# A change to a kernel

A Trainium2 kernel in raw Bass. Each change is traced through the code before it is run; then its result is given, and at the end why.

## The inputs

From the reference program:

~~~python
kernel_name = 'mk_decoder_preln_d4_seqx_r8_1f1ff6'
~~~

The reference program's inputs, by name, type and shape:

~~~text
x: float32 [8, 256, 128]
ctx_1024: float32 [8, 512, 128]
mask_BxSxS2_ik1: int32 [8, 256, 512]
mask_SxS2_ik0: int32 [256, 512]
L0_attn_wq: float32 [128, 1024]
L0_attn_wk_down: float32 [128, 64]
L0_attn_wv_down: float32 [128, 64]
L0_attn_wk_up: float32 [32, 128]
L0_attn_wv_up: float32 [32, 128]
L0_attn_wo: float32 [1024, 128]
L0_xattn_w_q: float32 [128, 128]
L0_xattn_w_k: float32 [128, 128]
L0_xattn_w_v: float32 [128, 128]
L0_xattn_w_o: float32 [128, 128]
L0_ffn_gate_w: float32 [16, 128]
L0_ffn_w1: float32 [16, 128, 512]
L0_ffn_w2: float32 [16, 512, 128]
L1_attn_Wq: float32 [8, 128, 16]
L1_attn_bq: float32 [8, 16]
L1_attn_Wk: float32 [8, 128, 16]
L1_attn_bk: float32 [8, 16]
L1_attn_Wv: float32 [8, 128, 16]
L1_attn_bv: float32 [8, 16]
L1_attn_Wc2q: float32 [8, 16, 8]
L1_attn_bc2q: float32 [8, 8]
L1_attn_Wo: float32 [128, 128]
L1_attn_bo: float32 [128]
L1_attn_g1: float32 [128]
L1_attn_beta1: float32 [128]
L1_attn_g2: float32 [128]
L1_attn_beta2: float32 [128]
L1_attn_W1: float32 [128, 512]
L1_attn_b1: float32 [512]
L1_attn_Wm: float32 [512, 8]
L1_attn_bm: float32 [8]
L1_attn_Wqo: float32 [8, 512]
L1_attn_bqo: float32 [512]
L1_attn_W2: float32 [512, 128]
L1_attn_b2: float32 [128]
L1_xattn_Wq: float32 [128, 128]
L1_xattn_bq: float32 [128]
L1_xattn_Wk: float32 [128, 128]
L1_xattn_bk: float32 [128]
L1_xattn_Wv: float32 [128, 128]
L1_xattn_bv: float32 [128]
L1_xattn_Wo: float32 [128, 128]
L1_xattn_bo: float32 [128]
L1_ffn_gate_query: float32 [16, 128]
L1_ffn_log_temp: float32 []
L1_ffn_w1: float32 [16, 128, 512]
L1_ffn_b1: float32 [16, 512]
L1_ffn_w2: float32 [16, 512, 128]
L1_ffn_b2: float32 [16, 128]
L2_attn_Wq: float32 [128, 1024]
L2_attn_Wkv: float32 [128, 512]
L2_attn_Wo: float32 [1024, 128]
L2_attn_bo: float32 [128]
L2_xattn_Wq: float32 [128, 128]
L2_xattn_bq: float32 [128]
L2_xattn_Wk: float32 [128, 128]
L2_xattn_bk: float32 [128]
L2_xattn_Wv: float32 [128, 128]
L2_xattn_bv: float32 [128]
L2_ffn_gate_w: float32 [8, 128]
L2_ffn_expert_gate: float32 [8, 352, 128]
L2_ffn_expert_up: float32 [8, 352, 128]
L2_ffn_expert_down: float32 [8, 128, 352]
L2_ffn_shared_gate: float32 [352, 128]
L2_ffn_shared_up: float32 [352, 128]
L2_ffn_shared_down: float32 [128, 352]
L3_attn_Wa: float32 [3072, 128]
L3_attn_Wout_w: float32 [128, 1024]
L3_attn_Wout_b: float32 [128]
L3_xattn_Wq: float32 [128, 128]
L3_xattn_bq: float32 [128]
L3_xattn_Wk: float32 [128, 128]
L3_xattn_bk: float32 [128]
L3_xattn_Wv: float32 [128, 128]
L3_xattn_bv: float32 [128]
L3_xattn_Wo: float32 [128, 128]
L3_xattn_bo: float32 [128]
L3_ffn_router_w: float32 [32, 128]
L3_ffn_router_b: float32 [32]
L3_ffn_weights1: float32 [32, 128, 32]
L3_ffn_bias1: float32 [32, 32]
L3_ffn_weights2: float32 [32, 32, 128]
L3_ffn_bias2: float32 [32, 128]
~~~

## The kernel

This version passes the check below. Parts that the changes do not touch are left out, as marked.

~~~python
import concourse.bass as bass
from concourse import mybir
from concourse.alu_op_type import AluOpType as ALU
from contextlib import ExitStack
import numpy as np
F32 = mybir.dt.float32
BF16 = mybir.dt.bfloat16
I32 = mybir.dt.int32
U32 = mybir.dt.uint32
ACT = mybir.ActivationFunctionType
AX = mybir.AxisListType.X
P = 128
B = 8
S = 256
QT = S // P
NT = B * QT
KX = 512
EPS = 1e-5
QUARTER = 4
MAX_ROW = 72
STACK = MAX_ROW + 3
M_LATER = 2
M1_AT = 1
RING = 8
BANK = 512
MASKED_FINITE = -1e9
MASKED = -1e30
class Step:
    def __init__(self, sem, per_pass):
        self.sem, self.per_pass = sem, per_pass
    def after(self, b, k):
        return b * self.per_pass + (k + 1)
def wait_step(eng, step, b, k):
    eng.wait_ge(step.sem, step.after(b, k))
class Semaphores:
    def __init__(self, nc, ctx, prefix):
        self.nc, self.ctx, self.prefix, self.used, self.steps = nc, ctx, prefix, [], []
    def __call__(self, name):
        self.used.append(self.ctx.enter_context(self.nc.semaphore(self.prefix + name)))
        return self.used[-1]
    def step(self, name, per_pass):
        self.steps.append(Step(self(name), per_pass))
        return self.steps[-1]
    def start(self, eng):
        for step in self.steps:
            eng.sem_inc(step.sem, 1)
# ... lines 47 to 56 left out
            def _(sp):
                for first, end in runs:
                    sp.sem_clear(range(first, end))
def attention(nc, x_sb, const, w, cfg):
# ... lines 61 to 70 left out
    nkt = nkeys // P
    vcols = cfg["vcols"]
    small = hd < 32
    gh = 4 if small else hpc
    groups = H // gh
# ... lines 76 to 83 left out
    last_unit = lambda g: ((g + 1) * gh - 1) // hpu
    with ExitStack() as ctx:
        sb = lambda n, s, d=F32: ctx.enter_context(nc.sbuf_tensor(cfg["name"] + n, s, d))
        ps = lambda n, s, d=F32: ctx.enter_context(nc.psum_tensor(cfg["name"] + n, s, d))
        sem = Semaphores(nc, ctx, cfg["name"])
# ... lines 89 to 123 left out
        def source(par):
            return sources[:, par if small else 0, :] if cross else xT[:]
        if small:
# ... lines 127 to 129 left out
            q_dram = nc.dram_tensor(cfg["name"] + "q_dram", [5, P, S], BF16)
            k_dram = nc.dram_tensor(cfg["name"] + "k_dram", [3, P, nkeys], BF16)
            m_dram = nc.dram_tensor(cfg["name"] + "m_dram", [2, 3, H, S], BF16)
            one_rows = nc.dram_tensor(cfg["name"] + "one_rows", [H * nkeys], BF16)
# ... lines 134 to 148 left out
            headsT = sb("headsT", [P, S])
# ... lines 150 to 191 left out
        took = {(who, st): sem.step(f"{who}_took_{st}_", max(1, sum(i[2] == who and stage[n] == st for n, i in enumerate(items))))
                for who in ("act", "dve") for st in range(5)}
        def item(kind, which=0):
            return [n for n, i in enumerate(items) if i[0] == kind][which]
        def made(eng, b, n):
            wait_step(eng, full[stage[n]], b, sum(stage[m] == stage[n] for m in range(n + 1)))
        def taken(eng, b, n):
            key = (items[n][2], stage[n])
            wait_step(eng, took[key], b, sum((items[m][2], stage[m]) == key for m in range(n + 1)))
        def took_sem(n):
            return took[items[n][2], stage[n]].sem
# ... lines 203 to 220 left out
        exp_done = sem.step("exp_done", units)
        pv_done = sem.step("pv_done", groups)
# ... lines 223 to 227 left out
        o_done = sem.step("o_done", groups)
# ... lines 229 to 241 left out
        mask_made = sem("mask_made")
        def outputs(g, par):
            if small:
                return ps_o[:, 0, 1:2] if g == groups else ps_o[:, 0, g % 2:g % 2 + 1]
            return ps_o[:, (par * (groups + 1) + g) % 2]
        def two_back(eng, step, b):
            if not (isinstance(b, int) and b == 0):
                wait_step(eng, step, b - 1, 0)
        def order_by_parts():
            front = [("ln", 0), ("ln_rest", 0)]
            for n, it in enumerate(items):
                if it[0] == "m":
                    front.append(("negate", it[1]))
                front.append(("item", n))
            m_first = front.index(("item", item("m")))
            if halves == 2:
                front.remove(("item", item("m", 1)))
                front.insert(m_first + M_LATER, front.pop(m_first))
            rear, g, unread = [], 0, []
            for u in range(units + 4):
                if u < units:
                    rear.append(("scores", u))
                if u == 1:
                    rear.append(("project", 0))
                if u == 2:
                    rear.append(("add", 0))
                rear += [("outputs", k) for k in unread]
                unread = []
                while g < groups and last_unit(g) + 2 <= u:
                    rear.append(("values", g))
                    unread.append(g)
                    g += 1
            both = []
            for i, (kind, k) in enumerate(rear):
                both.append((kind, k, -1 if kind in ("project", "add") else 0))
                if halves == 2 and i == M1_AT:
                    both.append(("item", item("m", 1), 0))
                places = max(1, len(rear) * 9 // 10)
                both += [(f[0], f[1], 1) for j, f in enumerate(front) if min(j * places // len(front), len(rear) - 1) == i]
            return both
        def order_by_slots():
            after_scores = {0: [("negate", 1, 0), ("ln", 0, 2)], 2: [("outputs", 3, -1)], 6: [("outputs", 0, 0)],
                            8: [("negate", 0, 1)], 10: [("outputs", 1, 0)], 14: [("outputs", 2, 0)]}
            between = {1: [("item", item("m", 1), 0)], 2: [("item", item("q8"), 2)], 3: [("item", item("k"), 2)],
                       4: [("item", item("norm", 0), -1)], 5: [("item", item("norm", 1), -1)],
                       6: [("item", item("headsT"), -1)], 7: [("project", 0, -1)], 9: [("item", item("m", 0), 1)]}
            at_end = {0: [("ln_rest", 0, 2), ("stack", 3, 1)], 1: [("item", item("x"), 2), ("values", 3, -1)],
                      2: [("item", item("v"), 1)], 3: [("split", 0, 2)], 5: [("values", 0, 0)], 7: [("add", 0, -1)],
                      9: [("values", 1, 0)], 10: [("stack", 0, 2)], 11: [("stack", 1, 2)], 12: [("stack", 2, 2)],
                      13: [("values", 2, 0)]}
            first = {a: n for n, (kind, a, who) in enumerate(items) if kind == "s"}
            slots = []
            for u in range(units):
                slots.append(("scores", u, 0))
                slots += after_scores.get(u, [])
                slots.append(("item", first[u, 0], 1))
                slots += between.get(u, [])
                slots.append(("item", first[u, 1], 1))
                slots += at_end.get(u, [])
            return slots
        both = order_by_slots() if small else order_by_parts()
        furthest = 2 if small else 1
        rounds = (B - 1 - furthest) // 2
        order = [(k, off) for kind, k, off in both if kind == "item"]
        bank_of, before = {}, {}
        for pos, (n, off) in enumerate(order):
# ... lines 308 to 314 left out
        def previous(n, b):
            last_n, back = before[n]
            steps = 0
            while isinstance(b, int) and not 0 <= b - back < B:
                last_n, back = before[last_n][0], back + before[last_n][1]
                steps += 1
                if steps > 2 * len(items):
                    return None, 0
            return last_n, back
        def passes(eng, emit):
            def straight(seq):
                for kind, k, off in both:
                    if 0 <= seq + off < B:
                        emit(kind, k, seq + off, (seq + off) % 2)
            if masked and small:
                for seq in range(-furthest, B + 1):
                    straight(seq)
# ... lines 332 to 338 left out
            for seq in range(2 * rounds + 1, B + 1):
                straight(seq)
        def split(eng, name, steps, b):
            x, r, part = whole[name], rest[name], parts[name]
            zero = const["zero"][:].broadcast_to(list(x.shape))
            eng.tensor_tensor(part[:, 0, :], x[:], zero, ALU.add).then_inc(steps.sem, 1)
            wait_step(eng, steps, b, 1)
            eng.tensor_tensor(r[:], x[:], part[:, 0, :], ALU.subtract).then_inc(steps.sem, 1)
            wait_step(eng, steps, b, 2)
            eng.tensor_tensor(part[:, 1, :], r[:], zero, ALU.add).then_inc(steps.sem, 1)
            wait_step(eng, steps, b, 3)
            eng.tensor_tensor(part[:, 2, :], r[:], part[:, 1, :], ALU.subtract).then_inc(steps.sem, 1)
        with nc.Block() as block:
# ... lines 352 to 446 left out
            def _(dve):
# ... lines 448 to 457 left out
                def step(kind, k, b, par):
# ... lines 459 to 567 left out
                    if kind == "outputs" and not small:
                        g, o = k, outputs(k, par)
                        wait_step(dve, pv_done, b, g + 1)
                        dve.reciprocal(sums[:, g % 2, :], o[:, 1, :]).then_inc(sum_steps.sem, 1)
                        wait_step(dve, sum_steps, b, g + 1)
                        if g == 0:
                            wait_step(dve, y_full, b, 0)
                        dve.tensor_tensor(oT[:, g, :], o[:, 0, :], sums[:, g % 2, :], ALU.mult).then_inc(o_done.sem, 1)
                    if kind == "add":
                        wait_step(dve, y_full, b, 1)
# ... lines 578 to 588 left out
            def _(act):
                act.wait_ge(ready, n_ready)
                act.wait_ge(weights, nloads)
                def step(kind, k, b, par):
                    if kind == "item" and items[k][2] == "act":
# ... lines 594 to 597 left out
                        if kind == "x":
                            act.activation(xT[:], bank[:, 0:S], ACT.Copy).then_inc(took_sem(n), 1)
                        elif kind == "some":
                            act.activation(some_row[:], bank[:, 0:S], ACT.Copy).then_inc(took_sem(n), 1)
                        elif kind == "headsT":
                            wait_step(act, y_full, b, 0)
                            act.activation(headsT[:], bank[:, 0:S], ACT.Copy).then_inc(took_sem(n), 1)
                        elif kind == "lat":
                            act.activation(lat[:], bank[0:64, :].rearrange("p (a s) -> p a s", a=2),
                                           ACT.Copy).then_inc(took_sem(n), 1)
                        elif kind == "q8":
                            wait_step(act, q_split, b, 0)
                            if qk_bias:
                                act.activation(whole["q"][:], bank[:, 0:S], ACT.Identity, bias=b_q[:]).then_inc(
                                    took_sem(n), 1)
                            else:
                                act.activation(whole["q"][:], bank[:, 0:S], ACT.Copy).then_inc(took_sem(n), 1)
                        elif kind == "q":
                            if a == 0:
                                two_back(act, t_full, b)
# ... lines 618 to 623 left out
                            last.then_inc(took_sem(n), 1)
                        elif kind == "k":
                            if small:
                                wait_step(act, k_split, b, 0)
                            elif a == 0 and mask_each:
                                two_back(act, t_full, b)
                            k_out = whole["k"][:] if small else kT[:, par, a, :]
# ... lines 631 to 633 left out
                            else:
                                act.activation(k_out, bank[:, 0:nkeys], ACT.Copy).then_inc(took_sem(n), 1)
                        elif kind == "v":
                            if a == 0:
                                two_back(act, pv_done, b)
                            if small:
                                act.activation(v[:, par, :, :, 0:hd], bank.rearrange("p (t h d) -> p t h d", t=nkt, h=H),
                                               ACT.Copy).then_inc(took_sem(n), 1)
                            else:
                                act.activation(v[:, par].rearrange("p t c -> p (t c)")[:, a * BANK:(a + 1) * BANK], bank,
                                               ACT.Copy).then_inc(took_sem(n), 1)
                    if kind == "scores":
                        u = k
                        wait_step(act, t_full, b, u + 1)
                        if u >= 8:
                            wait_step(act, pv_done, b, ((u - 7) * hpu - 1) // gh + 1)
                        elif u == 0:
                            wait_step(act, pv_done, b, 0)
                        pt = ps_t[:, u % 2, :].rearrange("p (h c) -> p h c", h=hpu)[:, :, 0:used]
                        pr = p_ring[:, u % RING, :].rearrange("p (h c) -> p h c", h=hpu)[:, :, 0:used]
                        act.activation(pr, pt, ACT.Exp, scale=scale).then_inc(exp_done.sem, 1)
                    if kind == "outputs" and small:
                        wait_step(act, pv_done, b, k + 1)
                        if k == 0:
                            wait_step(act, full[3], b, 0)
                        act.activation(oT[:, k, :], outputs(k, par)[:, 0, :], ACT.Copy).then_inc(o_done.sem, 1)
                passes(act, step)
            @block.tensor
            def _(pe):
                pe.wait_ge(ready, n_ready)
                pe.wait_ge(weights, nloads)
                if masked and not mask_each:
                    pe.wait_ge(mask_made, 2)
                def step(kind, k, b, par):
                    if kind == "item":
                        n, it = k, items[k]
                        kind, a = it[0], it[1]
                        last_n, back = previous(n, b)
                        if last_n is not None:
                            taken(pe, b - back, last_n)
                        bank = ps_ring[:, bank_of[n], :]
                        if kind == "x":
                            wait_step(pe, ln_done, b, 3 * QT + 1)
                            for t in range(QT):
                                last = pe.transpose(bank[:, t * P:(t + 1) * P], xn[:, t, :], const["ident"][:])
                        elif kind == "some":
                            wait_step(pe, mask_steps, b, mask_steps.per_pass)
                            for t in range(QT):
                                last = pe.matmul(bank[:, t * P:(t + 1) * P], const["ones_bf"][:], some_diag[:, t, :],
                                                 start=True, stop=True)
                        elif kind == "norm":
                            wait_step(pe, o_done, b, groups)
                            for g in range(groups):
                                last = pe.transpose(bank[:, g * P:(g + 1) * P], oT[:, g, a * P:(a + 1) * P], const["ident"][:])
                        elif kind == "headsT":
                            taken(pe, b, item("norm", 1))
                            for t in range(QT):
                                last = pe.transpose(bank[:, t * P:(t + 1) * P], heads_out[:, t].rearrange("p h d -> p (h d)"),
                                                    const["ident"][:])
                        elif kind == "lat":
                            taken(pe, b, item("x"))
                            pe.matmul(bank[0:64, 0:S], w_k[:], xT[:], start=True, stop=True)
                            last = pe.matmul(bank[0:64, S:2 * S], w_v[:], xT[:], start=True, stop=True)
                        elif kind in ("q", "q8"):
                            taken(pe, b, item("x"))
                            a = a or 0
                            last = pe.matmul(bank[:, 0:S], w_q[:, a * P:(a + 1) * P], xT[:], start=True, stop=True)
                            if rope:
                                last = pe.matmul(bank[:, S:2 * S], w_qr[:, a * P:(a + 1) * P], xT[:], start=True, stop=True)
                        elif kind == "k":
                            if cross:
                                wait_step(pe, src_loaded, b, 16)
# ... lines 706 to 730 left out
                        else:
                            h, qt = a
                            if n == first_s:
# ... lines 734 to 736 left out
                                if rope:
                                    wait_step(pe, k_turned, b, 2 * nkc)
                                    wait_step(pe, qm_done, b, H)
                            if small and h % QUARTER == 0 and qt == 0:
                                wait_step(pe, stacked[h // QUARTER], b, 6 * 16)
                            queries = q_stack[0:MAX_ROW, par, h, :] if small else qm[:, par, h, :]
                            keys = k_stack[0:MAX_ROW, par, h, :] if small else kT[:, par, cfg["kchunk"](h), :]
                            for t in ([qt] if qt is not None else range(QT)):
                                seen_keys = P * (t + 1) if causal else nkeys
                                out = bank[:, 0:seen_keys] if qt is not None else bank[:, S * t:S * t + seen_keys]
                                last = pe.matmul(out, queries[:, t * P:(t + 1) * P], keys[:, 0:seen_keys], start=True,
                                                 stop=small or not masked)
                                if masked and not small:
                                    last = pe.matmul(out, const["ident_bf"][:], mask_q[:, t, :], start=False, stop=True)
                                if causal:
# ... lines 752 to 754 left out
                    if kind == "scores":
                        u = k
                        if u % (units // halves) == 0:
                            half = u // (units // halves)
                            if small and isinstance(b, int) and b == 0 and u == 0:
                                pe.wait_ge(ones_in, 6 * 16)
                            if small:
                                wait_step(pe, m_stacked[half], b, 16)
                            else:
                                taken(pe, b, item("m", half))
                        if u >= 2:
                            wait_step(pe, exp_done, b, u - 1)
                        else:
                            wait_step(pe, exp_done, b, 0)
                        for j in range(hpu):
                            h = u * hpu + j
                            for col, t, q0, nq in pieces:
                                out = ps_t[:, u % 2, j * hcols + col:j * hcols + col + nq]
                                queries = q_stack[0:STACK, par, h, :] if small else qm[:, par, h, :]
                                keys = k_stack[0:STACK, par, h, :] if small else kT[:, par, cfg["kchunk"](h), :]
                                last = pe.matmul(out, keys[:, t * P:(t + 1) * P], queries[:, q0:q0 + nq], start=True,
                                          stop=small and not masked)
                                diag = causal
                                if not small:
                                    last = pe.matmul(out, const["max_rows"][:, h, :], m_rows[:, half_of(h), par, q0:q0 + nq],
                                                     start=False, stop=not masked)
                                if masked:
                                    last = pe.matmul(out, const["ident_bf"][:], mask_k[:, par if mask_each else 0, t, q0:q0 + nq], start=False, stop=True)
                                if diag:
                                    last = pe.matmul(out[:, 0:P], const["ident_bf"][:], const["causal_k"][:], start=False,
                                                     stop=True, skip_group_check=True)
                        last.then_inc(t_full.sem, 1)
                    if kind == "values":
                        g = k
                        wait_step(pe, exp_done, b, last_unit(g) + 1)
                        if small:
                            if g == 1:
                                wait_step(pe, x_done, b, 0)
                            elif g >= 2:
                                wait_step(pe, o_done, b, g - 1)
                        elif g == 1:
                            wait_step(pe, x_done, b, 0)
                        else:
                            wait_step(pe, o_done, b, max(0, g - 1))
                        for i, (col, t, q0, nq) in enumerate(pieces):
                            for j in range(gh):
                                h = g * gh + j
                                u = h // hpu
                                c0 = (h % hpu) * hcols + col
                                prob = p_ring[:, u % RING, c0:c0 + nq]
                                if small:
                                    val, rows = v[:, par, t, h, :], slice(32 * j, 32 * j + 32)
                                else:
                                    hv = cfg["vhead"](h)
                                    val, rows = v[:, par, t, hv * hd:(hv + 1) * hd], slice(hd * j, hd * j + hd)
                                last = pe.matmul(outputs(g, par)[rows, 0, q0:q0 + nq], val, prob, start=(i == 0),
                                                 stop=(i == len(pieces) - 1), skip_group_check=True)
                        if not small:
                            for i, (col, t, q0, nq) in enumerate(pieces):
                                for j in range(gh):
                                    h = g * gh + j
                                    u = h // hpu
                                    c0 = (h % hpu) * hcols + col
                                    prob = p_ring[:, u % RING, c0:c0 + nq]
                                    last = pe.matmul(outputs(g, par)[hd * j:hd * j + hd, 1, q0:q0 + nq], const["ones"][:, 0:hd], prob,
                                                     start=(i == 0), stop=(i == len(pieces) - 1), skip_group_check=True)
                        last.then_inc(pv_done.sem, 1)
                    if kind == "project":
                        if small:
                            taken(pe, b, item("headsT"))
                            wait_step(pe, o_done, b, groups)
                        else:
                            wait_step(pe, o_done, b, groups)
                        if groups == 1:
                            wait_step(pe, x_done, b, 0)
                        for t in range(QT):
                            if small:
                                last = pe.matmul(outputs(groups, par)[:, 0, t * P:(t + 1) * P], headsT[:, t * P:(t + 1) * P],
                                                 w_o[:, 0, :], start=True, stop=True)
                                continue
                            for g in range(groups):
                                last = pe.matmul(outputs(groups, par)[:, 0, t * P:(t + 1) * P], oT[:, g, t * P:(t + 1) * P],
                                                 w_o[:, g, :], start=(g == 0), stop=(g == groups - 1))
                        last.then_inc(y_full.sem, 1)
                passes(pe, step)
        sem.clear()
def normalize_all(nc, x_sb, xn, xT, const, name, to_dram=None):
    with ExitStack() as ctx:
        sb = lambda n, s, d=F32: ctx.enter_context(nc.sbuf_tensor(name + n, s, d))
        sem = Semaphores(nc, ctx, name)
# ... lines 845 to 847 left out
        if xT is not None:
            ps_x = ctx.enter_context(nc.psum_tensor(name + "ps_x", [P, 4, BANK], F32))
        stat_steps, powered, normed = sem("stat_steps"), sem("powered"), sem("normed")
        turned, copied, stored = sem("turned"), sem("copied"), sem("stored")
        with nc.Block() as block:
            @block.vector
            def _(dve):
                for t in range(NT):
                    dve.bn_stats(stats[:, t, :], x_sb[:, t, :]).then_inc(stat_steps, 1)
                for t in range(NT):
                    dve.wait_ge(stat_steps, t + 1)
                    dve.bn_aggr(mean_var[:, t, :], stats[:, t, :]).then_inc(stat_steps, 1)
                dve.wait_ge(stat_steps, 2 * NT)
                dve.tensor_scalar(mean_var[:, :, 1], mean_var[:, :, 1], EPS, None, ALU.add).then_inc(stat_steps, 1)
                dve.wait_ge(powered, 1)
                for t in range(NT):
                    dve.tensor_scalar(xn[:, t, :], x_sb[:, t, :], mean_var[:, t, 0:1], rstd[:, t:t + 1], ALU.subtract,
                                      ALU.mult).then_inc(normed, 1)
            @block.gpsimd
            def _(pool):
                pool.wait_ge(stat_steps, 2 * NT + 1)
                pool.tensor_tensor(rstd[:], mean_var[:, :, 1], const["minus_half"][:], ALU.pow).then_inc(powered, 1)
            @block.tensor
            def _(pe):
                for t in range(NT if xT is not None else 0):
                    pe.wait_ge(normed, t + 1)
                    pe.transpose(ps_x[:, t // 4, (t % 4) * P:(t % 4 + 1) * P], xn[:, t, :], const["ident"][:]).then_inc(
                        turned, 1)
            @block.scalar
            def _(act):
                for c in range(4 if xT is not None else 0):
                    act.wait_ge(turned, 4 * (c + 1))
                    act.activation(xT[:, c * BANK:(c + 1) * BANK], ps_x[:, c, :], ACT.Copy).then_inc(copied, 1)
            @block.sync
            def _(sp):
                sem.start(sp)
                if to_dram is not None:
                    for what, dst in to_dram:
                        if what == "xn":
                            sp.wait_ge(normed, NT)
                        s = xn if what == "xn" else x_sb
                        sp.dma_start(dst.rearrange("(t p) d -> p t d", p=P), s[:]).then_inc(stored, 16)
                    sp.wait_ge(stored, 16 * len(to_dram))
        sem.clear()
def ffn_argmax_experts(nc, x_sb, const, w, cfg):
    E, HID = 32, 32
    CH = E * HID // P
    EC = P // HID
    NB = NT * P // BANK
    TB = BANK // P
    with ExitStack() as ctx:
        sb = lambda n, s, d=F32: ctx.enter_context(nc.sbuf_tensor(cfg["name"] + n, s, d))
        sem = Semaphores(nc, ctx, cfg["name"])
# ... lines 901 to 917 left out
        ps = ctx.enter_context(nc.psum_tensor(cfg["name"] + "ps", [P, 8, BANK], F32))
# ... lines 919 to 926 left out
        LOADED = 16 * len(loads)
        with nc.Block() as block:
            @block.sync
            def _(sp):
                sem.start(sp)
                for dst, s in loads:
                    sp.dma_start(dst, s).then_inc(loaded, 16)
            @block.gpsimd
            def _(pool):
                pool.memset(ohTb[:], 0.0)
                pool.memset(ohT[:], 0.0).then_inc(zeroed, 1)
# ... lines 938 to 1019 left out
def ffn_dense_experts(nc, x_sb, const, w, cfg):
    E, HID = 8, 352
    parts = [(0, P), (P, P), (2 * P, HID - 2 * P)]
    NB = NT * P // BANK
    TB = BANK // P
    U = E + 1
    with ExitStack() as ctx:
        sb = lambda n, s, d=F32: ctx.enter_context(nc.sbuf_tensor(cfg["name"] + n, s, d))
        sem = Semaphores(nc, ctx, cfg["name"])
# ... lines 1029 to 1046 left out
        comb_dram = nc.dram_tensor(cfg["name"] + "comb_dram", (NT, E, P), F32, kind="Internal").ap()
        ps = ctx.enter_context(nc.psum_tensor(cfg["name"] + "ps", [P, 8, BANK], F32))
# ... lines 1049 to 1058 left out
        LOADED = 16 * len(loads)
# ... lines 1060 to 1077 left out
                def hidden_products(dve, blk, u):
                    for i, (c0, n) in enumerate(parts):
                        k = 3 * u + i
                        wait_step(dve, g_out, blk, k + 1)
                        wait_step(dve, u_full, blk, k + 1)
                        if i == 0:
                            wait_step(dve, y_full, blk, max(0, u - 1))
                        dve.tensor_tensor(hid[0:n, u % 2, i, :], gated[0:n, k % 2, :], ps[0:n, 2 + k % 2, :], ALU.mult).then_inc(
                            h_out.sem, 1)
                link = [0]
                def chain(ins):
                    link[0] += 1
                    ins.then_inc(route, 1)
                    dve.wait_ge(route, link[0])
                def spread(a):
                    return a.rearrange("p (t a) -> p t a", a=1).broadcast_to([P, NT, E])
# ... lines 1094 to 1161 left out
                def down(blk, u):
                    wait_step(pe, h_out, blk, 3 * u + 3)
                    if u == 0:
                        wait_step(pe, y_out, blk, 0)
                    for i, (c0, n) in enumerate(parts):
                        last = pe.matmul(ps[:, 6, :], w_d[0:n, u, i, :], hid[0:n, u % 2, i, :], start=(u == 0 and i == 0),
                                         stop=(u == U - 1 and i == 2))
                    last.then_inc(y_full.sem, 1)
# ... lines 1170 to 1191 left out
def ffn_capacity_experts(nc, x_sb, const, w, cfg):
    E, HID = 16, 512
    CAP = int(1.25 * NT * P / E)
    HC = HID // P
    PLACES = E * CAP
    HALF = CAP // 2
    PT = PLACES // P
    with ExitStack() as ctx:
        sb = lambda n, s, d=F32: ctx.enter_context(nc.sbuf_tensor(cfg["name"] + n, s, d))
        sem = Semaphores(nc, ctx, cfg["name"])
# ... lines 1202 to 1207 left out
        small = sb("small", [P, 6, NT])
# ... lines 1209 to 1220 left out
        slot_dram = nc.dram_tensor(cfg["name"] + "slot_dram", (PLACES, P), F32, kind="Internal").ap()
        y_dram = nc.dram_tensor(cfg["name"] + "y_dram", (PLACES, P), F32, kind="Internal").ap()
        ps = ctx.enter_context(nc.psum_tensor(cfg["name"] + "ps", [P, 8, BANK], F32))
# ... lines 1224 to 1269 left out
                def chain(ins):
                    link[0] += 1
                    ins.then_inc(route, 1)
                    dve.wait_ge(route, link[0])
                def spread(a):
                    return a.rearrange("p (t a) -> p t a", a=1).broadcast_to([P, NT, E])
                def by_expert(a):
                    return a.rearrange("p (a e) -> p a e", a=1).broadcast_to([P, NT, E])
# ... lines 1278 to 1372 left out
def ffn_choosing_experts(nc, x_sb, const, w, cfg):
    E, HID, CAP, ROUNDS = 16, 512, int(S * 2.0 / 16), 6
    HC = HID // P
    BQ = P // CAP
    J = B // BQ
    ROWS = J * P
    with ExitStack() as ctx:
        sb = lambda n, s, d=F32: ctx.enter_context(nc.sbuf_tensor(cfg["name"] + n, s, d))
        sem = Semaphores(nc, ctx, cfg["name"])
        xn = sb("xn", [P, NT, P])
        xT = sb("xT", [P, NT * P])
        xn_dram = nc.dram_tensor(cfg["name"] + "xn_dram", (NT * P, P), F32, kind="Internal").ap()
        sum_dram = nc.dram_tensor(cfg["name"] + "sum_dram", (NT * P, P), F32, kind="Internal").ap()
# ... lines 1386 to 1409 left out
        ps = ctx.enter_context(nc.psum_tensor(cfg["name"] + "ps", [P, 8, BANK], F32))
# ... lines 1411 to 1456 left out
                def spread(a):
                    return a.rearrange("p (t a) -> p t a", a=1).broadcast_to([P, QT * B, E])
# ... lines 1459 to 1590 left out
def attention_fidelity(nc, x_sb, y_all, const, w, name):
    H, HD, NQ = 8, 16, 8
    ratio, eps_cos = 0.5, 1e-8
    QROWS = H * NQ
    with ExitStack() as ctx:
        sb = lambda n, s, d=F32: ctx.enter_context(nc.sbuf_tensor(name + n, s, d))
        sem = Semaphores(nc, ctx, name)
# ... lines 1598 to 1623 left out
        ps = ctx.enter_context(nc.psum_tensor(name + "ps", [P, 8, BANK], F32))
# ... lines 1625 to 1634 left out
        neg_done, exp_done, p_turned = sem.step("neg_done", 1), sem.step("exp_done", H), sem.step("p_turned", H)
        p_out, o_full = sem.step("p_out", H), sem.step("o_full", 2)
        sum_steps, o_done = sem.step("sum_steps", 4), sem.step("o_done", 2)
# ... lines 1638 to 1641 left out
        LOADED = 16 * len(loads)
        with nc.Block() as block:
            @block.sync
            def _(sp):
                sem.start(sp)
                for dst, s in loads:
                    sp.dma_start(dst, s).then_inc(loaded, 16)
# ... lines 1649 to 1669 left out
            def _(dve):
                dve.wait_ge(ready, 4)
                dve.wait_ge(loaded, LOADED)
                with dve.Fori(0, B) as b:
# ... lines 1674 to 1719 left out
                    def weights(h):
                        s = h % 2
                        wait_step(dve, sin_done, b, h + 1)
                        flat = lambda a: a.rearrange("p t k -> p (t k)")
                        dve.scalar_tensor_tensor(flat(fid[:, s]), flat(sine[:, s]), 0.1, flat(fid[:, s]), ALU.mult,
                                                 ALU.mult).then_inc(u_done.sem, 1)
                        wait_step(dve, u_done, b, h + 1)
                        wait_step(dve, mix_done, b, h + 1)
                        dve.tensor_tensor(z[:, h], fid[:, s], mixed[:, s], ALU.add).then_inc(z_done.sem, 1)
                        wait_step(dve, z_done, b, h + 1)
                        dve.tensor_reduce(mx[:, h, :], z[:, h], AX, ALU.max).then_inc(mx_done.sem, 1)
# ... lines 1731 to 1740 left out
                    for g in range(2):
# ... lines 1742 to 1746 left out
                        wait_step(dve, sum_steps, b, 2 * g + 2)
                        dve.tensor_tensor(oT[:, g, :], ps[:, 7 - g, 0:S], sums[:, g, :], ALU.mult).then_inc(o_done.sem, 1)
                    wait_step(dve, y_full, b, 1)
                    dve.tensor_tensor(attn[:], ps[:, 0, 0:S].rearrange("p (t d) -> p t d", t=QT), xn[:], ALU.add).then_inc(
# ... lines 1751 to 1756 left out
            def _(act):
                act.wait_ge(ready, 4)
                act.wait_ge(loaded, LOADED)
                with act.Fori(0, B) as b:
# ... lines 1761 to 1775 left out
                    for h in range(H):
                        wait_step(act, p_turned, b, max(0, h - 1))
                        for t in range(QT):
                            last = act.activation(prob[:, h % 2, t, :], z[:, h, t, :], ACT.Exp, scale=ratio,
                                                  bias=negm[:, h, t:t + 1])
                        last.then_inc(exp_done.sem, 1)
            @block.tensor
            def _(pe):
                pe.wait_ge(ready, 4)
                pe.wait_ge(loaded, LOADED)
                with pe.Fori(0, B) as b:
# ... lines 1787 to 1810 left out
                    for h in range(H):
# ... lines 1812 to 1822 left out
                        last.then_inc(s_full.sem, 1)
                    def values(g):
                        wait_step(pe, p_out, b, 4 * g + 4)
                        for t in range(QT):
                            for j in range(4):
                                last = pe.matmul(ps[32 * j:32 * j + 32, 7 - g, 0:S], v[:, t, 4 * g + j, :], probT[:, 4 * g + j, t, :],
                                                 start=(t == 0), stop=(t == QT - 1), skip_group_check=True)
                        last.then_inc(o_full.sem, 1)
                    wait_step(pe, mix_done, b, H)
                    for h in range(H):
                        wait_step(pe, exp_done, b, h + 1)
                        wait_step(pe, p_out, b, max(0, h - 1))
                        for q in range(QT):
# ... lines 1836 to 1841 left out
                    values(1)
                    wait_step(pe, o_done, b, 2)
                    for t in range(QT):
                        for g in range(2):
# ... lines 1846 to 1849 left out
def fidelity_tail(nc, x_sb, y_all, const, w, name):
    FF, NQ = 512, 8
    FC, NB = FF // P, NT * P // BANK
    TB = BANK // P
    with ExitStack() as ctx:
        sb = lambda n, s, d=F32: ctx.enter_context(nc.sbuf_tensor(name + n, s, d))
        sem = Semaphores(nc, ctx, name)
# ... lines 1857 to 1871 left out
        ps = ctx.enter_context(nc.psum_tensor(name + "ps", [P, 8, BANK], F32))
# ... lines 1873 to 1880 left out
        LOADED = 16 * len(loads)
        ROUND = 1.5 * 2.0 ** 23
        with nc.Block() as block:
            @block.sync
            def _(sp):
                sem.start(sp)
                for dst, s in loads:
                    sp.dma_start(dst, s).then_inc(loaded, 16)
            @block.vector
            def _(dve):
                def row(i, n=NT):
                    return rows[:, i:i + 1, :].broadcast_to([P, n, P])
# ... lines 1893 to 1971 left out
        sem = Semaphores(nc, ctx, name)
# ... lines 1973 to 1975 left out
            def _(dve):
                dve.tensor_tensor(n1[:], n1[:], rows[:, 2:3, :].broadcast_to([P, NT, P]), ALU.mult).then_inc(added, 1)
                dve.wait_ge(added, 1)
                dve.tensor_tensor(n1[:], n1[:], rows[:, 3:4, :].broadcast_to([P, NT, P]), ALU.add).then_inc(added, 1)
                dve.wait_ge(added, 2)
                dve.tensor_tensor(x_sb[:], x_sb[:], n1[:], ALU.add).then_inc(added, 1)
        sem.clear()
def attention_fidelity_layer(nc, x_sb, const, w, cfg):
    with nc.sbuf_tensor(cfg["name"] + "y_all", [P, NT, P], F32) as y_all:
        attention_fidelity(nc, x_sb, y_all, const, w, cfg["name"])
        fidelity_tail(nc, x_sb, y_all, const, w, cfg["name"] + "tail_")
def load_constants(nc, ctx, x_sb, x, const_in):
    const = {n: ctx.enter_context(nc.sbuf_tensor("const_" + n, list(a.shape), BF16 if n in BF16_CONSTS else F32))
             for n, a in const_in.items()}
    with ExitStack() as own:
        sem = Semaphores(nc, own, "start_")
        loaded, rounded = sem("loaded"), sem("rounded")
        wide = {n: own.enter_context(nc.sbuf_tensor("wide_" + n, list(const_in[n].shape), F32)) for n in BF16_CONSTS}
        with nc.Block() as block:
            @block.sync
            def _(sp):
                sp.dma_start(x_sb[:], x.rearrange("b (t p) d -> p (b t) d", p=P)).then_inc(loaded, 16)
                for n, a in const_in.items():
                    sp.dma_start(wide[n][:] if n in wide else const[n][:], a).then_inc(loaded, 16)
            @block.vector
            def _(dve):
                dve.wait_ge(loaded, 16 * (1 + len(const_in)))
                for n in BF16_CONSTS:
                    dve.tensor_copy(const[n][:], wide[n][:]).then_inc(rounded, 1)
        sem.clear()
    return const
def decoder(nc, x, out, const_in, layers):
    steps = {"L0f": ffn_capacity_experts, "L1f": ffn_choosing_experts, "L2f": ffn_dense_experts, "L3f": ffn_argmax_experts,
             "L1a": attention_fidelity_layer}
    with ExitStack() as ctx:
        x_sb = ctx.enter_context(nc.sbuf_tensor("x_sb", [P, NT, P], F32))
        const = load_constants(nc, ctx, x_sb, x, const_in)
        pool_dma = lambda n: ctx.enter_context(nc.semaphore(n))
# ... lines 2014 to 2018 left out
        with nc.semaphore("stored") as stored, nc.Block() as block:
            @block.sync
            def _(sp):
                sp.dma_start(out.rearrange("b (t p) d -> p (b t) d", p=P), x_sb[:]).then_inc(stored, 16)
                sp.wait_ge(stored, 16)
ORDER = ["L0a", "L0x", "L0f", "L1a", "L1x", "L1f", "L2a", "L2x", "L2f", "L3a", "L3x", "L3f"]
# ... lines 2025 to 2054 left out
def rope_table():
    d=64
    inv=(1.0/10000.0**(np.arange(0,d,2,dtype=np.float32)/d)).astype(np.float32)
    f=np.outer(np.arange(256,dtype=np.float32),inv).astype(np.float32)
    f=np.concatenate([f,f],1)
    cos,sin=np.cos(f).T.astype(np.float32),np.sin(f).T.astype(np.float32)
    sgn=np.where(np.arange(64)<32,-1,1).astype(np.float32)[:,None]
    t=np.stack([cos,sin*sgn],1)
    return np.concatenate([t,t],0)
BF16_CONSTS=('ident_bf','max_rows','causal_q','causal_k','expert_rows','before','ones_bf')
A=np.ascontiguousarray
def col(a): return A(np.reshape(a,(-1,1)))
def row(a): return A(np.reshape(a,(1,-1)))
def rows_o(wo_in_out,H,hd):
    if hd==8:
        return A(wo_in_out.reshape(128,1,128))
    return A(wo_in_out.reshape(-1,128,128).transpose(1,0,2))
def layouts(I):
    D={}
    W={}
# ... lines 2075 to 2079 left out
    T=lambda a:A(np.asarray(a).T)
# ... lines 2081 to 2137 left out
ATTENTIONS={
# ... lines 2139 to 2146 left out
def kernel(**inputs):
# ... lines 2148 to 2151 left out
    def dram(name, a):
        arrays[name] = np.ascontiguousarray(a)
        return nc.dram_tensor(name, arrays[name].shape, mybir.dt.from_np(arrays[name].dtype), kind="ExternalInput").ap()
# ... lines 2155 to 2162 left out
    out = nc.dram_tensor("out", (B, S, P), F32, kind="ExternalOutput").ap()
# ... lines 2164 to 2167 left out
~~~

## The check

Each version is built for the chip and then run in the instruction-level simulator with its race detector on. The run must end, and the outputs must be finite and agree with the reference within bounds. A version can fail by a data race, a semaphore race, a deadlock, NaN or inf, wrong values, a read of memory that it has not written, or a refusal by the build. The simulator fills memory that was never written with NaN and refuses most reads of bytes that still belong to an earlier tile.

## Change 1, to the kernel above

~~~diff
--- before.py
+++ after.py
@@ -280,15 +280,16 @@
                 both += [(f[0], f[1], 1) for j, f in enumerate(front) if min(j * places // len(front), len(rear) - 1) == i]
             return both
         def order_by_slots():
-            after_scores = {0: [("negate", 1, 0), ("ln", 0, 2)], 2: [("outputs", 3, -1)], 6: [("outputs", 0, 0)],
-                            8: [("negate", 0, 1)], 10: [("outputs", 1, 0)], 14: [("outputs", 2, 0)]}
-            between = {1: [("item", item("m", 1), 0)], 2: [("item", item("q8"), 2)], 3: [("item", item("k"), 2)],
+            after_scores = {0: [("negate", 1, 0), ("ln", 0, 2)], 3: [("outputs", 3, -1)], 7: [("outputs", 0, 0)],
+                            8: [("negate", 0, 1)], 11: [("outputs", 1, 0)], 15: [("outputs", 2, 0)]}
+            between = {1: [("item", item("m", 1), 0)], 2: [("values_second", 3, -1), ("item", item("q8"), 2)], 3: [("item", item("k"), 2)],
                        4: [("item", item("norm", 0), -1)], 5: [("item", item("norm", 1), -1)],
-                       6: [("item", item("headsT"), -1)], 7: [("project", 0, -1)], 9: [("item", item("m", 0), 1)]}
-            at_end = {0: [("ln_rest", 0, 2), ("stack", 3, 1)], 1: [("item", item("x"), 2), ("values", 3, -1)],
-                      2: [("item", item("v"), 1)], 3: [("split", 0, 2)], 5: [("values", 0, 0)], 7: [("add", 0, -1)],
-                      9: [("values", 1, 0)], 10: [("stack", 0, 2)], 11: [("stack", 1, 2)], 12: [("stack", 2, 2)],
-                      13: [("values", 2, 0)]}
+                       6: [("values_second", 0, 0), ("item", item("headsT"), -1)], 10: [("values_second", 1, 0)],
+                       14: [("values_second", 2, 0)], 7: [("project", 0, -1)], 9: [("item", item("m", 0), 1)]}
+            at_end = {0: [("ln_rest", 0, 2), ("stack", 3, 1)], 1: [("item", item("x"), 2), ("values_first", 3, -1)],
+                      2: [("item", item("v"), 1)], 3: [("split", 0, 2)], 5: [("values_first", 0, 0)], 7: [("add", 0, -1)],
+                      9: [("values_first", 1, 0)], 10: [("stack", 0, 2)], 11: [("stack", 1, 2)], 12: [("stack", 2, 2)],
+                      13: [("values_first", 2, 0)]}
             first = {a: n for n, (kind, a, who) in enumerate(items) if kind == "s"}
             slots = []
             for u in range(units):
@@ -647,7 +648,9 @@
                         wait_step(act, t_full, b, u + 1)
                         if u >= 8:
                             wait_step(act, pv_done, b, ((u - 7) * hpu - 1) // gh + 1)
-                        elif u == 0:
+                        elif small and u % gh == 0 and not (isinstance(b, int) and b == 0):
+                            wait_step(act, pv_done, b - 1, (u + RING) // gh + 1)
+                        elif u == 0 and not small:
                             wait_step(act, pv_done, b, 0)
                         pt = ps_t[:, u % 2, :].rearrange("p (h c) -> p h c", h=hpu)[:, :, 0:used]
                         pr = p_ring[:, u % RING, :].rearrange("p (h c) -> p h c", h=hpu)[:, :, 0:used]
@@ -784,19 +787,23 @@
                                     last = pe.matmul(out[:, 0:P], const["ident_bf"][:], const["causal_k"][:], start=False,
                                                      stop=True, skip_group_check=True)
                         last.then_inc(t_full.sem, 1)
-                    if kind == "values":
+                    if kind in ("values", "values_first", "values_second"):
                         g = k
-                        wait_step(pe, exp_done, b, last_unit(g) + 1)
-                        if small:
+                        key_tiles = {"values": range(nkt), "values_first": (0, 1), "values_second": (2, 3)}[kind]
+                        if kind != "values_second":
+                            wait_step(pe, exp_done, b, last_unit(g) + 1)
+                        if small and kind != "values_second":
                             if g == 1:
                                 wait_step(pe, x_done, b, 0)
-                            elif g >= 2:
-                                wait_step(pe, o_done, b, g - 1)
-                        elif g == 1:
+                            if g >= 1:
+                                wait_step(pe, o_done, b, g)
+                        elif not small and g == 1:
                             wait_step(pe, x_done, b, 0)
-                        else:
+                        elif not small:
                             wait_step(pe, o_done, b, max(0, g - 1))
                         for i, (col, t, q0, nq) in enumerate(pieces):
+                            if small and i not in key_tiles:
+                                continue
                             for j in range(gh):
                                 h = g * gh + j
                                 u = h // hpu
@@ -818,7 +825,8 @@
                                     prob = p_ring[:, u % RING, c0:c0 + nq]
                                     last = pe.matmul(outputs(g, par)[hd * j:hd * j + hd, 1, q0:q0 + nq], const["ones"][:, 0:hd], prob,
                                                      start=(i == 0), stop=(i == len(pieces) - 1), skip_group_check=True)
-                        last.then_inc(pv_done.sem, 1)
+                        if kind != "values_first":
+                            last.then_inc(pv_done.sem, 1)
                     if kind == "project":
                         if small:
                             taken(pe, b, item("headsT"))
~~~

### Trace

**1. Hunks in order.**
- `order_by_slots`: `outputs` entries move from slots 2, 6, 10, 14 to 3, 7, 11, 15. Each `values` becomes `values_first` at its old place, plus a `values_second` one slot later (2, 6, 10, 14). `project` stays in `between[7]`, `headsT` in `between[6]`, `add` at the end of slot 7.
- ACT `scores`: the `p_ring` reuse wait on `pv_done` changes for units below 8.
- PE `values`: split by `key_tiles`. The `o_done` wait becomes `wait_step(pe, o_done, b, g)` for g >= 1.
- PE: `pv_done` is incremented only when the kind is not `values_first`.

**2. Shapes of the small path.** The evacuation of `v` views a 512-wide bank as `t=nkt, h=H` with heads of 8 columns (`if hd==8`), so H = 16 and nkt = 4. `gh` = 4 and `groups` = 4. One `first[u, 0]` per unit gives 16 units and hpu = 1, so `last_unit(g)` = 4g+3. Key tiles (0, 1) and (2, 3) cover four pieces, if `pieces` has one per key tile (its line is left out). Semaphores start at 1, so `wait_step(.., b, k)` means all earlier passes plus k of this one.

**3. Does the new `p_ring` wait protect each slot?** At b >= 1, unit 0 overwrites what unit 8 of b-1 left, which belongs to group 2. The wait is `pv_done, b - 1, (0 + 8)//4 + 1` = 3 groups. Unit 4 overwrites unit 12 (group 3) and waits for 4. Units 1-3 and 5-7 share these groups. Unit 8 waits for (8-8)//4+1 = 1 and unit 12 for 2. `pv_done` rises on the second half, whose matmuls follow the first half's on PE, and the Trainium skill's TensorE page says MATMULs complete in program order. The ring is covered.

**4. Can these waits form a cycle?** Exp 4 needs group 3 of b-1, whose second half sits in `between[2]`. PE reaches it after scores 2, which needs only exp 0. Exp 8 needs group 0 (`between[6]`), and PE's scores 8 needs exp 6. Exp 12 needs group 1, which finishes in slot 10. `values_first` 1 in slot 9 needs `outputs` 0, which ACT issues after exp 7. `values_first` 2 in slot 13 needs `outputs` 1, after exp 11. `values_first` 3 in the next slot 1 needs `outputs` 2, after exp 15, whose `pv_done` comes in slot 14. Every awaited item is earlier; no cycle appears.

**5. Is an open accumulation group broken between halves?** Each first matmul has `start=(i == 0)` and the second half ends with `stop=(i == len(pieces) - 1)`. Group 0 is open from the end of slot 5 to `between[6]`, group 1 from 9 to 10, group 2 from 13 to 14, group 3 from 1 to 2. `project`, the other PE writer of `ps_o`, is in slot 7. No `start=True` write lands in `ps_o` meanwhile, so the bits survive.

**6. How many banks does the small `ps_o` use?** `outputs` returns `ps_o[:, 0, g % 2:g % 2 + 1]`, and for g == groups `ps_o[:, 0, 1:2]`. ACT copies `outputs(k, par)[:, 0, :]` whole into `oT[:, k, :]`, whose columns `norm` reads as two P-wide parts, so the last axis is S = 256 fp32 = 1024 bytes. Indices 0 and 1 are neighbouring halves of 2048 bytes, one bank. The declaration is left out, but these accesses fix the stride. `project`, writing half 1, therefore shares a bank with even groups in half 0. The skill's PSUM page says two engines on one bank and quadrant collide even at disjoint columns, reads included.

**7. Is each ACT read ordered against the next `values`?** Group 1 waits `o_done` 1, group 2 waits 2, group 3 waits 3. Group 0 has no `o_done` wait. `outputs` 3 of b-1 is now issued after exp 3, while scores 5 waits only for exps 0 to 3, so scores alone no longer orders it. PE executes `norm` in `between[4]`, however, with `wait_step(pe, o_done, b, groups)` for b-1, which includes `outputs` 3. That closes group 0.

**8. Is `project` ordered against `outputs` 0?** In the old order ACT ran exp 6, `outputs` 0, then the `headsT` copy in `between[6]`. PE's `project` does `taken(pe, b, item("headsT"))`, and with ACT a strict FIFO whose `headsT` copy came later, that wait implied the earlier read had finished.

In the new order ACT runs exp 6, the `headsT` copy, exp 7, then `outputs` 0 of pass b. PE runs `values_second` 0, the `headsT` transpose, s(6,1), scores 7, s(7,0), then `project` of b-1.

**9. What does `project` now wait for?** `taken` of `headsT` is met before exp 7. `wait_step(pe, o_done, b, groups)` carries b-1 and counts through `outputs` 3 of b-1, not `outputs` 0 of b. Scores 7 waits `exp_done` for 6 units, exps 0 to 5. The ring wait of s(7,0) refers to an earlier item's taker. None of these passes `outputs` 0.

In the other direction, `outputs` 0 waits `pv_done, b, 1` and `full[3], b, 0`. Neither counts `y_full`, which `project` raises. The two are therefore unordered: PE writes half 1 of the `ps_o` bank over all partitions while ACT may be reading half 0 of it.

For seq = 1, `project` of b = 0 meets `outputs` 0 of b = 1, and each steady pass repeats it. The timing is close too: both become possible around scores 7.

**10. Does the read by `add` suffer as well?** DVE's `add` waits `y_full, b, 1` and then uses the projection in the same bank. Since `project` no longer implies that `outputs` 0 ended, the ACT and DVE reads may also overlap. The body of `add` is left out, so this stays secondary.

**11. Weighing.** Ring reuse, progress and accumulation close, and the new `o_done, b, g` wait covers the `values` writes of groups 1 to 3, as the wait of `norm` does for group 0. The remaining hole is `project` against `outputs` 0, left when the read moved behind the `headsT` copy that used to order it. The columns are disjoint, but the unordered bank access exists on every steady pass. The forecast is a data race in the form of a PSUM bank conflict.

Verdict before the run: it fails with a data race (chance of passing: 12 in 100).

### Result

The version failed with a data race.

~~~text
PsumBankConflict: PSUM bank conflict (core 0): Activation READ(L0x_ps_o) and the earlier PE WRITE(L0x_ps_o) both use PSUM bank 7, partitions 0-31, and nothing orders them: the earlier instruction is PE instruction #1487 and engine Activation is only synchronized with PE instructions through #1484.
Prior Instruction I-4958 :  PE Matmult out=[dt.float32@L0x_ps_o_set+384:[[512, 128], [1, 128]]] in=[dt.float32@L0x_w_o_set:[[128, 128], [1, 128]], dt.float32@L0x_headsT_set+128:[[256, 128], [1, 128]]] start_tensor_calc=True stop_tensor_calc=True tile_size=(128, 128) tile_position=(0, 0)  update:S[L0x_y_full]++1
Current Instruction I-4008 : ACT Activation wait:S[L0x_full_3_]>=R[Activation_tmp_4005] out=[dt.float32@L0x_oT_set:[[1024, 128], [1, 256]]] in=[dt.float32@L0x_ps_o_set:[[512, 128], [1, 256]], 0, 1, 0] func=ActivationFunctionType.Copy  update:S[L0x_o_done]++1
~~~

## Trying a fix

Step 9 found this: the prior PE write at `L0x_ps_o_set+384`, raising `L0x_y_full`, is `project`; the current Activation read, waiting on `L0x_full_3_`, is `outputs` 0. The repair must return that read ahead of the `headsT` copy on ACT, which `project` awaits.

~~~diff
--- before.py
+++ after.py
@@ -281,9 +281,9 @@
             return both
         def order_by_slots():
-            after_scores = {0: [("negate", 1, 0), ("ln", 0, 2)], 3: [("outputs", 3, -1)], 7: [("outputs", 0, 0)],
+            after_scores = {0: [("negate", 1, 0), ("ln", 0, 2)], 3: [("outputs", 3, -1)],
                             8: [("negate", 0, 1)], 11: [("outputs", 1, 0)], 15: [("outputs", 2, 0)]}
             between = {1: [("item", item("m", 1), 0)], 2: [("values_second", 3, -1), ("item", item("q8"), 2)], 3: [("item", item("k"), 2)],
                        4: [("item", item("norm", 0), -1)], 5: [("item", item("norm", 1), -1)],
-                       6: [("values_second", 0, 0), ("item", item("headsT"), -1)], 10: [("values_second", 1, 0)],
+                       6: [("values_second", 0, 0), ("outputs", 0, 0), ("item", item("headsT"), -1)], 10: [("values_second", 1, 0)],
                        14: [("values_second", 2, 0)], 7: [("project", 0, -1)], 9: [("item", item("m", 0), 1)]}
             at_end = {0: [("ln_rest", 0, 2), ("stack", 3, 1)], 1: [("item", item("x"), 2), ("values_first", 3, -1)],
~~~

ACT now finishes `outputs` 0 before the `headsT` copy whose count `project` awaits, so both `project` and the later `add` come after that read. PE raises `pv_done` in `values_second` 0, ahead of the new read, so no cycle appears through `pv_done`. The halves stay split and item order, hence bank assignment, is unchanged. Left-out waits on `pv_done` or the pieces list could still hide a second fault, but the known bank accesses all close. Chance of passing: 86 in 100.

The patched version passed the check.

The pass confirms that restoring the read ahead of the `headsT` copy removes the reported conflict; the patched version was not run on a chip. The patch cures the fault by the order that `taken(pe, b, item("headsT"))` supplies. The split halves stay. It gives up only the later place of `outputs` 0, and so the room between `values_second` 0 and that read on ACT. The try's "must" is too strong: making `project` wait for the `o_done` of that read, on the passes that have one, would be another place to mend.

## Why change 1 failed

The deciding rule is from the Trainium skill's PSUM page: a TensorE write and a ScalarE read on one bank and quadrant collide even at disjoint columns, with an error and mostly wrong reads. Before the change, ACT issued `outputs` 0 ahead of the `headsT` copy, and `project` waited for that copy. Change 1 put the read behind the copy, so the same wait no longer covered it. A run on a chip would be exposed to this whenever the two accesses overlap in time; that run was not made.

The trace in hindsight. The forecast was right. Steps 8 and 9 decided it and hold. Step 6 inferred the shared bank from the accesses because the declaration is left out; the 512-element partition stride in the message agrees with it. Step 9's remark on the ring wait of s(7,0) rested on left-out lines, the assignment of `bank_of` and of takers. Step 10 rested on the left-out body of `add`, and the message does not show whether that second overlap existed in the failing version. The patched version excludes it, since `project` raises `y_full` only after waiting for the `headsT` copy, which follows `outputs` 0 on ACT. It keeps the split halves, the `p_ring` waits and the `values` waits, and the check found no fault in what steps 3, 4, 5 and 7 argued.

To carry over. When a PSUM read is moved in one engine's static order, check whether another engine's wait on a neighbouring instruction of that queue was what ordered a write into the same bank and quadrant, even at other columns and for another sequence.
